# A change to a kernel

A Trainium2 kernel in raw Bass. Each change is traced through the code before it is run; then its result is given, and at the end why.

## The inputs

From the reference program:

~~~python
kernel_name = 'mk_hybrid_d2_jaxref_r8_0ae144'
~~~

The reference program's inputs, by name, type and shape:

~~~text
L0_attn_a_hidden_states: float32 [8, 256, 256]
L0_attn_a_Wq: float32 [2048, 256]
L0_attn_a_Wk: float32 [2048, 256]
L0_attn_a_Wv: float32 [2048, 256]
L0_attn_a_Wg: float32 [2048, 256]
L0_attn_a_Wo: float32 [256, 2048]
L0_attn_a_Ws1: float32 [16, 256]
L0_attn_a_Ws2: float32 [1024, 16]
L0_attn_a_bs2: float32 [1024]
L0_attn_a_g_norm_weight: float32 [128]
L0_attn_b_norm_w: float32 [256]
L0_attn_b_in_proj_w: float32 [3072, 256]
L0_attn_b_in_proj_b: float32 [3072]
L0_attn_b_conv_w: float32 [1536, 1, 4]
L0_attn_b_conv_b: float32 [1536]
L0_attn_b_x_proj_w: float32 [3096, 1536]
L0_attn_b_x_proj_b: float32 [3096]
L0_attn_b_A_log: float32 [24]
L0_attn_b_log2_alpha_base: float32 [24]
L0_attn_b_log2_beta: float32 [24]
L0_attn_b_surprise_ema: float32 [24]
L0_attn_b_out_proj_w: float32 [256, 1536]
L0_attn_b_out_proj_b: float32 [256]
L0_attn_b_res_gate: float32 [1]
L0_ffn_w_gate_up: float32 [2048, 256]
L0_ffn_w_proj: float32 [256, 1024]
L1_attn_a_qkv: float32 [256, 768]
L1_attn_a_o_proj: float32 [256, 256]
L1_attn_a_gamma: float32 [256]
L1_attn_a_beta: float32 [256]
L1_attn_b_w_q: float32 [256, 2048]
L1_attn_b_w_kv: float32 [256, 1024]
L1_attn_b_w_dense: float32 [2048, 256]
L1_ffn_gate_w: float32 [64, 256]
L1_ffn_w1: float32 [64, 176, 256]
L1_ffn_w2: float32 [64, 256, 176]
L1_ffn_w3: float32 [64, 176, 256]
L1_ffn_sw1: float32 [352, 256]
L1_ffn_sw2: float32 [256, 352]
L1_ffn_sw3: float32 [352, 256]
~~~

## The kernel

This version passes the check below. Parts that the changes do not touch are left out, as marked.

~~~python
from contextlib import ExitStack
import concourse.bass as bass
from concourse import mybir
F32 = mybir.dt.float32
BF16 = mybir.dt.bfloat16
F32R = mybir.dt.float32r
U32 = mybir.dt.uint32
I32 = mybir.dt.int32
ALU = mybir.AluOpType
ACT = mybir.ActivationFunctionType
AX = mybir.AxisListType
P = 128
BATCH, SEQ, D = 8, 256, 256
TILES = BATCH * SEQ // P
# ... lines 15 to 20 left out
class Steps:
    def __init__(self, engine, sem):
        self.engine, self.sem, self.base, self.n, self.first = engine, sem, 0, 0, 0
    def mark(self, instruction):
        instruction.then_inc(self.sem, 1)
        self.n += 1
        return self.n
    def wait(self, n):
        self.engine.wait_ge(self.sem, self.base + n)
    def done(self, instruction):
        self.wait(self.mark(instruction))
# ... lines 32 to 60 left out
        self.nc, self.layer, self.stack, self.sems = nc, layer, ExitStack(), []
# ... lines 62 to 68 left out
    def sb(self, name, shape, dt=F32):
        return self.stack.enter_context(self.nc.sbuf_tensor(f"{self.layer}_{name}", shape, dt))
    def ps(self, name, shape, dt=F32):
        return self.stack.enter_context(self.nc.psum_tensor(f"{self.layer}_{name}", shape, dt))
    def sem(self, name):
        self.sems.append(self.nc.alloc_semaphore(name=f"{self.layer}_{name}"))
        return self.sems[-1]
# ... lines 76 to 78 left out
        self.hidden, self.add, self.y_added = hidden, add, y_added
        self.rounds, self.tiles, self.chunks = rounds, tiles, chunks
# ... lines 81 to 84 left out
        self.ident = s.sb("ident", [P, P])
# ... lines 86 to 89 left out
def setup_block(nc, g, a, x_in, load=None):
    with Scope(nc, "setup") as s:
        loaded, made, own = s.sem("x_loaded"), s.sem("constants_made"), s.sem("pool_steps")
        with nc.Block() as block:
            @block.sync
            def _(sp):
                for h in range(4):
                    t = slice(h * TILES // 4, (h + 1) * TILES // 4)
                    sp.dma_start(g.x[:, t, :], x_in.rearrange("b (u p) d -> p (b u) d", p=P)[:, t, :]).then_inc(loaded, 16)
                sp.dma_start(g.ssm_norm_w[:], a["norm_wT"]).then_inc(loaded, 16)
                sp.dma_start(g.gamma[:], a["gammaT"]).then_inc(loaded, 16)
                sp.dma_start(g.beta[:], a["betaT"]).then_inc(loaded, 16)
                if load:
                    load(sp)
                sp.wait_ge(loaded, 7 * 16)
            @block.gpsimd
            def _(pool):
                st = Steps(pool, own)
                st.mark(nc.gpsimd.memset(g.ones[:], 1.0))
                st.mark(nc.gpsimd.memset(g.ident[:], 0.0))
                st.done(nc.gpsimd.memset(g.minus_half[:], -0.5))
                nc.gpsimd.affine_select(out=g.ident[:], in_=g.ident[:], compare_op=ALU.not_equal, fill=1.0,
                                        base=0, pattern=[[-1, P]], channel_multiplier=1).then_inc(made, 1)
                nc.gpsimd.affine_select(out=g.upper[:], in_=g.ones[:], compare_op=ALU.is_ge, fill=0.0,
                                        base=0, pattern=[[1, P]], channel_multiplier=-1).then_inc(made, 1)
                pool.wait_ge(made, 2)
NT = TILES // 2
# ... lines 117 to 122 stand in the diff
        xr = None if keep is not None else [s.sb(f"xr{i}", [P, D]) for i in range(ring)]
# ... lines 124 to 130 stand in the diff
            return keep[:, t, :] if keep is not None else xr[t % ring][:]
        with nc.Block() as block:
            @block.sync
            def _(sp):
                if load:
                    load(sp)
            @block.vector
            def _(dve):
                st = Steps(dve, dve_steps)
# ... lines 140 to 143 left out
                def variance(h):
# ... lines 145 to 156 left out
                    V.tensor_scalar(mean[:, c], mean[:, c], 0.5, None, ALU.mult).then_inc(var_ready, 1)
                def apply(h):
                    r = both if second is not None else rstd
                    dve.wait_ge(rstd_ready, h + 1)
                    for t in range(h * NT, (h + 1) * NT):
                        if keep is None:
                            wait(dve, turned, t - ring + 1)
                        V.tensor_scalar(normed(t), g.x[:, t, :], mean[:, t:t + 1], r[:, t:t + 1],
                                        ALU.subtract, ALU.mult).then_inc(xr_ready, 1)
                collect(0)
                variance(0)
                collect(1)
# ... lines 169 to 174 stand in the diff
                    make(pool)
                st = Steps(pool, pool_steps)
                G = nc.gpsimd
                half = g.minus_half[:, 0:NT]
                def scales(h):
                    c = slice(h * NT, (h + 1) * NT)
                    pool.wait_ge(var_ready, h + 1)
                    if second is None:
                        G.tensor_tensor(rstd[:, c], ve[:, c], half, ALU.pow).then_inc(rstd_ready, 1)
                        return
                    st.done(G.tensor_tensor(rstd[:, c], ve[:, c], half, ALU.pow))
                    st.done(G.tensor_tensor(ratio[:, c], rstd[:, c], rstd[:, c], ALU.mult))
                    st.done(G.tensor_tensor(ratio[:, c], ratio[:, c], shift[:, c], ALU.mult))
                    st.done(G.tensor_scalar(ratio[:, c], ratio[:, c], second, None, ALU.add))
                    st.done(G.tensor_tensor(rstd2[:, c], ratio[:, c], half, ALU.pow))
                    G.tensor_tensor(both[:, c], rstd[:, c], rstd2[:, c], ALU.mult).then_inc(rstd_ready, 1)
# ... lines 191 to 203 stand in the diff
                    pe.wait_ge(xr_ready, t + 1)
                    wait(pe, stored, (t - ring + 1) * KD)
                    for k in range(KD):
                        last = nc.tensor.transpose(ps[t % ring][:, k, :], normed(t)[:, k * P:(k + 1) * P], g.ident[:])
                    last.then_inc(turned, 1)
            @block.scalar
            def _(act):
                for t in range(TILES):
                    act.wait_ge(turned, t + 1)
                    if scale is None:
                        nc.scalar.activation(g.xT[:, :, t * P:(t + 1) * P], ps[t % ring][:], ACT.Copy).then_inc(stored, KD)
                        continue
                    for k in range(KD):
                        nc.scalar.activation(g.xT[:, k, t * P:(t + 1) * P], ps[t % ring][:, k, :], ACT.Identity,
                                             scale=scale[:, k:k + 1],
                                             bias=0.0 if bias is None else bias[:, k:k + 1]).then_inc(stored, 1)
                act.wait_ge(stored, TILES * KD)
def wait(engine, sem, value):
    if not (isinstance(value, int) and value <= 0):
        engine.wait_ge(sem, value)
# ... lines 224 to 228 left out
HA, DA, MA = 16, 128, 64
PAIRS = HA // 2
CLAMP = 32.0
PAIR_W = 2 * 4 * DA
def attn_a_layer(nc, g, a):
    with Scope(nc, "attn_a") as s:
        w = [s.sb(f"w_{n}", [P, 2, KD, PAIR_W], F32R) for n in ("high", "low")]
        wo = s.sb("w_out", [P, HA, D])
# ... lines 237 to 246 left out
        def load(sp):
            sp.dma_start(ws1[:], a["ws1T"].rearrange("(k p) n -> p k n", p=P)).then_inc(small, 16)
            sp.dma_start(ws2[:], a["ws2b"]).then_inc(small, 16)
            sp.dma_start(gw[:], a["L0_attn_a_g_norm_weight"].rearrange("(p a) -> p a", a=1)).then_inc(small, 16)
            sp.dma_start(cos[:].rearrange("p c t -> p (c t)"), a["rope_cos"]).then_inc(small, 16)
            sp.dma_start(sin[:].rearrange("p c t -> p (c t)"), a["rope_sin"]).then_inc(small, 16)
            sp.dma_start(wo[:], a["woT"].rearrange("(h p) n -> p h n", p=P)).then_inc(small, 16)
            sp.dma_start(w_first[:], a["w_qkvg"][:, 0:PAIR_W].rearrange("(k p) n -> p k n", p=P)).then_inc(big, 16)
# ... lines 255 to 260 left out
    ps = [s.ps(f"ps{i}", [P, 512]) for i in range(2)]
    masked, s1_ready, s1_kept, done = (s.sem(n) for n in ("masked", "s1_ready", "s1_kept", "scaled"))
    with nc.Block() as block:
        @block.gpsimd
        def _(pool):
            nc.gpsimd.memset(s1[:], 1.0).then_inc(masked, 1)
            for i in range(2):
                for j in range(3):
                    nc.gpsimd.tensor_copy(tri[:, i, j, :], (g.ones if j == 1 else g.upper)[:]).then_inc(masked, 1)
        @block.vector
        def _(dve):
            dve.wait_ge(masked, 7)
            nc.vector.tensor_scalar(stri[:], tri[:], DA ** -0.5, None, ALU.mult).then_inc(done, 1)
            dve.wait_ge(small, 96)
            nc.vector.tensor_scalar(wo[:], wo[:], gw[:], 0.5, ALU.mult, ALU.mult).then_inc(done, 1)
            dve.wait_ge(big, 16)
            nc.vector.tensor_copy(w[0][:, 0], w_first[:]).then_inc(done, 1)
            dve.wait_ge(done, 3)
            nc.vector.tensor_tensor(w[1][:, 0], w_first[:], w[0][:, 0], ALU.subtract).then_inc(done, 1)
            dve.wait_ge(done, 4)
        @block.tensor
        def _(pe):
            pe.wait_ge(small, 96)
            for c in range(4):
                if c >= 2:
                    pe.wait_ge(s1_kept, c - 1)
                for k in range(KD):
                    last = nc.tensor.matmul(ps[c % 2][0:16, :], ws1[:, k, :], g.xT[:, k, c * 512:(c + 1) * 512],
                                            start=(k == 0), stop=(k == KD - 1))
                last.then_inc(s1_ready, 1)
        @block.scalar
        def _(act):
            act.wait_ge(masked, 7)
            for c in range(4):
                act.wait_ge(s1_ready, c + 1)
                nc.scalar.activation(s1[0:16, c * 512:(c + 1) * 512], ps[c % 2][0:16, :], ACT.Copy).then_inc(s1_kept, 1)
            act.wait_ge(s1_kept, 4)
def attn_a_block(nc, g, a, s, w, wo, ws2, s1, cos, sin, tri, stri):
    two = range(2)
    def ring(name, n, shape, dt=F32):
# ... lines 301 to 307 left out
    turned, crossed = ring("rope_a", 2, [P, 2, SEQ]), ring("rope_b", 2, [P, 2, SEQ])
    qT, kT = ring("qT", 2, [P, 2, SEQ]), ring("kT", 2, [P, 2, SEQ])
    at, w2 = s.sb("at", [P, 2, 3, P]), s.sb("w2", [P, 2, 3, P])
    okz, ex, exz, qv = (s.sb(n, [P, TPB, 2, MA]) for n in ("okz", "ex", "exz", "qv"))
    qvT = ring("qvT", 2, [P, SEQ])
    og, on, sqo = (s.sb(n, [P, 2, TPB, DA]) for n in ("og", "on", "sqo"))
# ... lines 314 to 328 left out
        s.sem(n) for n in ("slots_out", "q_out", "k_out", "vg_out", "sc_out", "ok_out", "sums_out", "esT_out", "qvT_out",
                           "w2_out", "o_out", "ogT_out", "y_out"))
    clipped, q_roped, k_roped, gs_kept, sc_masked, nmax_ready, enz_ready, qv_ready, w2_masked, og_ready, y_added = (
        s.sem(n) for n in ("clipped", "q_roped", "k_roped", "gs_kept", "sc_masked", "nmax_ready", "enz_ready", "qv_ready",
                           "w2_masked", "og_ready", "y_added"))
    es_ready, vg_kept, esT_kept, ex_ready, qvT_kept, oss_ready, ogT_kept = (
        s.sem(n) for n in ("es_ready", "vg_kept", "esT_kept", "ex_ready", "qvT_kept", "oss_ready", "ogT_kept"))
    on_ready, eps_set, osse_ready, rstd_ready, dve_steps = (s.sem(n) for n in ("on_ready", "eps_set", "osse_ready", "rstd_ready", "dve_steps"))
# ... lines 337 to 342 left out
    with nc.Block() as block:
        @block.sync
        def _(sp):
            for c in range((PAIRS - 1) * CHUNKS):
                wait(sp, w_low, c - 1)
                at_ = PAIR_W + c * P
                sp.dma_start(stage[c % 2][:], a["w_qkvg"][:, at_:at_ + P].rearrange("(k p) n -> p k n", p=P)).then_inc(w_staged[c % 2], 16)
# ... lines 350 to 668 left out
        def _(pool):
            G = nc.gpsimd
            def split_w(c):
# ... lines 672 to 675 left out
                G.tensor_copy(high, stage[c % 2][:]).then_inc(w_high, 1)
                pool.wait_ge(w_high, c + 1)
                G.tensor_tensor(low, stage[c % 2][:], high, ALU.subtract).then_inc(w_low, 1)
            def step(n, front, mid, late, last_):
                if late:
                    r = n - 1
                    pool.wait_ge(oss_ready, r + 1)
                    G.tensor_tensor(osse[:], oss[:], eps_o[:], ALU.add).then_inc(osse_ready, 1)
                    pool.wait_ge(osse_ready, r + 1)
                    wait(pool, og_ready, r)
                    G.tensor_tensor(orstd[:], osse[:], minus_half, ALU.pow).then_inc(rstd_ready, 1)
                if front and n + 1 < (PAIRS - 1) * CHUNKS:
                    split_w(n + 1)
            G.memset(eps_o[:], EPS_LN).then_inc(eps_set, 1)
            pool.wait_ge(eps_set, 1)
# ... lines 691 to 713 stand in the diff
            return t[:].unsqueeze(2).to_broadcast([P, per, GROUP])
# ... lines 715 to 789 stand in the diff
    rounds = TOKENS // NT
    two = range(2)
    with Scope(nc, layer) as s:
# ... lines 793 to 801 left out
        (x_high, x_low, gateup_ready, tanh_ready, h_ready, high_ready, squared, low_ready, summed, ss_ready, ss_copied,
         inv_ready, y_ready, dve_steps) = (s.sem(n) for n in (
             "x_high_ready", "x_low_ready", "gateup_ready", "tanh_ready", "h_ready", "high_ready", "squared",
             "low_ready", "summed", "ss_ready", "ss_copied", "inv_ready", "y_ready", "dve_steps"))
        y_added = [s.sem(f"y_added{i}") for i in two]
        with nc.Block() as block:
# ... lines 808 to 815 stand in the diff
                        if j == 0:
                            pe.wait_ge(x_low, m + 1)
                        wait(pe, h_ready, m * CH + j - 1)
                        for bank, at in ((gate[j % 2], j * P), (up[j % 2], H_FF + j * P)):
                            for k in range(KD):
                                for part in (xh, xl):
                                    last = mm(bank[:], guT[:, k, at:at + P], part[:, k, ds(m * NT, NT)],
                                              start=(k == 0 and part is xh), stop=(k == KD - 1 and part is xl))
                        last.then_inc(gateup_ready, 1)
                    def sum_squares():
                        pe.wait_ge(summed, (n + 1) * (CH - 1))
# ... lines 827 to 847 left out
            def _(act):
                for c in range(rounds):
                    nc.scalar.activation(xh[:, :, c * NT:(c + 1) * NT], g.xT[:, :, c * NT:(c + 1) * NT], ACT.Copy).then_inc(x_high, 1)
                def round_(n, p, back, front):
# ... lines 852 to 854 left out
                    for j in range(CH + 1):
# ... lines 856 to 859 left out
                        if j >= 1:
# ... lines 861 to 863 left out
                            nc.scalar.activation(hh[q][:, j - 1, :], h[(j - 1) % 2][:], ACT.Copy).then_inc(high_ready, 1)
                            wait(act, summed, m * (CH - 1) + (max(j - 3, 1) if j >= 3 else 0))
# ... lines 866 to 868 left out
            def _(pool):
                def round_(n, p, back, front):
                    m, q = n + 1, 1 - p
                    for j in range(CH):
                        if front and j:
# ... lines 874 to 876 left out
                            else:
                                pool.wait_ge(summed, m * (CH - 1) + j - 1)
                            nc.gpsimd.tensor_tensor(acc[q][:], sq[0][:] if j == 1 else acc[q][:], sq[j % 2][:], ALU.add).then_inc(summed, 1)
                        if back and j == 3:
                            pool.wait_ge(ss_copied, n + 1)
                            for i in two:
# ... lines 883 to 888 stand in the diff
                V = nc.vector
                for c in range(rounds):
                    dve.wait_ge(x_high, c + 1)
                    V.tensor_tensor(xl[:, :, c * NT:(c + 1) * NT], g.xT[:, :, c * NT:(c + 1) * NT],
                                    xh[:, :, c * NT:(c + 1) * NT], ALU.subtract).then_inc(x_low, 1)
                def round_(n, p, back, front):
                    m, q = n + 1, 1 - p
                    for j in range(CH + 1):
                        if back and j == 3:
                            dve.wait_ge(ss_ready, n + 1)
                            wait(dve, inv_ready, n)
                            V.tensor_scalar(ssum[:], ss[:], 1.0 / H_FF, 4 * EPS_F32, ALU.mult, ALU.add).then_inc(ss_copied, 1)
# ... lines 901 to 914 left out
                        if front and j >= 1:
# ... lines 916 to 918 left out
                            V.tensor_tensor(hl[q][:, j - 1, :], h[(j - 1) % 2][:], hh[q][:, j - 1, :],
                                            ALU.subtract).then_inc(low_ready, 1)
# ... lines 921 to 923 left out
HM, DM, SM = 24, 64, 64
# ... lines 925 to 928 left out
HT, HTILES = HB * SEQ, HB * TPB
# ... lines 930 to 943 left out
def conv_block(nc, g, a, s, xm, half):
    two = range(2)
    PAD = 3
    NT = 512
# ... lines 948 to 956 left out
    ps = [[s.ps(f"ps{i}{t}", [P, NT]) for t in two] for i in two]
# ... lines 958 to 960 left out
    dve_steps = s.sem("dve_steps")
    with nc.Block() as block:
        @block.sync
        def _(sp):
            for c in range(CM):
                if c == 1:
                    sp.dma_start(bias[:], a["in_bxT"]).then_inc(small, 16)
                    sp.dma_start(cw[:], a["conv_wT"].rearrange("(c p) n -> p c n", p=P)).then_inc(small, 16)
                    sp.dma_start(cb[:], a["conv_bT"]).then_inc(small, 16)
                wait(sp, ps_out, 2 * (c - RW) + 2)
                sp.dma_start(w[c % RW][:].rearrange("p k n -> p (k n)"),
                             a["in_wx"][c].rearrange("p k n -> p (k n)")).then_inc(w_loaded[c % RW], 16)
        @block.tensor
        def _(pe):
            for c in range(CM):
                pe.wait_ge(w_loaded[c % RW], 16 * (c // RW + 1))
                for t in two:
                    wait(pe, ps_kept, 2 * (c - 2) + t + 1)
                    at = half * HT + t * NT
                    for k in range(KD):
                        last = nc.tensor.matmul(ps[c % 2][t][:], w[c % RW][:, k, :], g.xT[:, k, at:at + NT],
                                                start=(k == 0), stop=(k == KD - 1))
                    last.then_inc(ps_out, 1)
# ... lines 984 to 1014 left out
        def _(pool):
            for i in two:
                nc.gpsimd.memset(xp[i][:, :, 0:PAD], 0.0).then_inc(padded, 1)
# ... lines 1018 to 1052 left out
def surprise_block(nc, g, a, s, xm, surprise, ab):
    M2 = 2 * HM
    NT = 512
# ... lines 1056 to 1064 left out
    ps = [s.ps(f"ps{i}", [M2, NT]) for i in range(2)]
    T = s.ps("T", [P, 8, M2])
    loaded, out, kept, turned, turned_kept, e_ready, steps = (s.sem(n) for n in (
# ... lines 1068 to 1070 left out
    with nc.Block() as block:
        @block.sync
        def _(sp):
            sp.wait_ge(zeroed, 1)
            sp.dma_start(w[:, :, 0:HM], a["xw_dt"].rearrange("(c p) n -> p c n", p=P)).then_inc(loaded, 16)
            sp.dma_start(w[:, :, HM:M2], a["head_mean"].rearrange("(c p) n -> p c n", p=P)).then_inc(loaded, 16)
            sp.dma_start(b[0:HM, :], a["xb_dt"]).then_inc(loaded, 16)
            for i, n in enumerate(("A_log", "log2_alpha_base", "log2_beta", "surprise_ema")):
                sp.dma_start(hv[:, i, :], bcast(a[f"L0_attn_b_{n}"], HM)).then_inc(loaded, 16)
        @block.gpsimd
        def _(pool):
            nc.gpsimd.memset(b[:], 0.0).then_inc(zeroed, 1)
# ... lines 1083 to 1113 left out
        def _(dve):
# ... lines 1115 to 1131 left out
            dt, mean = dm[:, :, 0:HM], dm[:, :, HM:M2]
# ... lines 1133 to 1142 left out
def scan_block(nc, g, a, s, xm, surprise, ab, half):
    two = range(2)
# ... lines 1145 to 1149 left out
    ow = s.sb("w_out", [P, 2, D])
# ... lines 1151 to 1188 left out
    dve_steps, act_steps, pool_steps = s.sem("dve_steps"), s.sem("act_steps"), s.sem("pool_steps")
# ... lines 1190 to 1204 left out
    with nc.Block() as block:
        @block.sync
        def _(sp):
# ... lines 1208 to 1212 left out
            def load_pair(c):
                wait(sp, z_out, (c - 1) * HB + 1)
                wait(sp, o_out, (c - 1) * HB)
                at = ds(c % 2, 1)
# ... lines 1217 to 1232 left out
        def _(pool):
            G = nc.gpsimd
# ... lines 1235 to 1279 left out
        def _(pe):
            mm, tr = nc.tensor.matmul, nc.tensor.transpose
            pe.wait_ge(loaded, 5 * 16)
            def round_(n, p, tail, back, front, split):
# ... lines 1284 to 1357 left out
                def part(chunks):
# ... lines 1359 to 1490 left out
def small_attn_layer(nc, g, a):
    with Scope(nc, "small") as s:
# ... lines 1493 to 1495 left out
        loaded, made = s.sem("loaded"), s.sem("made")
        def load(sp):
            sp.dma_start(wqkv[:], a["L1_attn_a_qkv"].rearrange("(k p) n -> p k n", p=P)).then_inc(loaded, 16)
            sp.dma_start(wo[:], a["L1_attn_a_o_proj"].rearrange("(k p) n -> p k n", p=P)).then_inc(loaded, 16)
        def make(pool):
# ... lines 1501 to 1506 left out
def small_attn_block(nc, g, s, wqkv, wo, neg, loaded, made):
    two = range(2)
# ... lines 1509 to 1528 left out
    dve_steps, act_steps = s.sem("dve_steps"), s.sem("act_steps")
    rounds = BATCH // 2
    with nc.Block() as block:
        @block.gpsimd
        def _(pool):
            def round_(r):
                for u in two:
                    pool.wait_ge(v_out[u], r)
                    nc.gpsimd.tensor_copy(xc[u][:], g.xT[:, :, ds((r * 2 + u) * SEQ, SEQ)]).then_inc(x_copied[u], 1)
            round_(0)
            with pool.Fori(1, rounds) as r:
                round_(r)
# ... lines 1541 to 1624 left out
        def _(dve):
# ... lines 1626 to 1628 left out
            def round_(r):
                st.enter(r, 2 * 4 + 2 * 2)
                for u in two:
# ... lines 1632 to 1636 left out
                    V.tensor_reduce(nmax[u][:, 1:2], sm[u][:, 1:3, :], AX.XY, ALU.max, negate=True).then_inc(max_ready[u], 1)
# ... lines 1638 to 1649 left out
                round_(r)
            for u in two:
                dve.wait_ge(y_added[u], rounds)
NE, TOPK, CAP, HE = 64, 6, 128, 176
# ... lines 1654 to 1660 stand in the diff
        weights = ExpertWeights(nc, a, s)
        with Scope(nc, f"{layer}_first") as f:
            xn = f.sb("xn", [P, TILES, D + NE])
# ... lines 1664 to 1670 stand in the diff
    def __init__(self, nc, a, s):
        self.nc, self.a = nc, a
        self.w13 = [s.sb(f"w13_{i}", [P, KD, 2 * HE]) for i in range(WEIGHTS)]
        self.w2 = [s.sb(f"w2_{i}", [W2_ROWS, 2, D]) for i in range(WEIGHTS)]
        self.loaded = [s.sem(f"w_loaded{i}") for i in range(WEIGHTS)]
    def load(self, e):
        i = e % WEIGHTS
        self.nc.sync.dma_start(self.w13[i][:].rearrange("p k n -> p (k n)"), self.a["w13T"][e]).then_inc(self.loaded[i], 16)
        self.nc.sync.dma_start(self.w2[i][:].rearrange("p k n -> p (k n)"), self.a["w2T"][e]).then_inc(self.loaded[i], 16)
def route_block(nc, g, a, layer, xn, xn_rows, x_rows, idx, weights):
    U = TILES // 2
    two = range(2)
    with Scope(nc, layer) as s:
# ... lines 1684 to 1697 left out
        (loaded, pads, made, scores_ready, stored, logits_out, max_ready, exp_ready, mask_ready, mask_turned, val_ready,
         found_ready, moved, merged_ready, merged_turned, idx_ready) = (s.sem(n) for n in (
             "loaded", "pads", "made", "scores_ready", "stored", "logits_out", "max_ready", "exp_ready", "mask_ready",
             "mask_turned", "val_ready", "found_ready", "moved", "merged_ready", "merged_turned", "idx_ready"))
        dve_steps = s.sem("dve_steps")
        shared = shared_expert(nc, g, a, f"{layer}_shared", s)
        with nc.Block() as block:
# ... lines 1705 to 1721 left out
            def _(pool):
                G = nc.gpsimd
                G.memset(zrow[:], 0.0).then_inc(made, 1)
                for r in two:
                    pool.wait_ge(made, r + 1)
                    G.iota(order[r * NE:(r + 1) * NE, :], pattern=[[-1, U * P]], base=TOKENS - r * U * P, channel_multiplier=0,
                           allow_small_or_imprecise_dtypes=True).then_inc(made, 1)
                pool.wait_ge(made, 3)
                G.iota(slot[:], pattern=[[0, 1]], base=0, channel_multiplier=1,
                       allow_small_or_imprecise_dtypes=True).then_inc(made, 1)
# ... lines 1732 to 1853 left out
def shared_expert(nc, g, a, layer, s):
    NT = 512
# ... lines 1856 to 1865 left out
    loaded, silu_ready, gateup_ready, tanh_ready, h_ready, y_ready, y_added = (s.sem(f"shared_{n}") for n in (
        "loaded", "silu_ready", "gateup_ready", "tanh_ready", "h_ready", "y_ready", "y_added"))
# ... lines 1868 to 1870 left out
        for c, (at, m) in enumerate(parts):
            sp.dma_start(w2[0:m, c, :], a["sw2T"][at:at + m, :]).then_inc(loaded, 16)
    def gate_up(pe, c, j):
        at, size = parts[j]
# ... lines 1875 to 1886 left out
        for j, (at, size) in enumerate(parts):
# ... lines 1888 to 1890 left out
    def tanh(act, c, j):
        at, size = parts[j]
# ... lines 1893 to 1896 left out
    def hidden(dve, c, j):
        at, size = parts[j]
# ... lines 1899 to 1913 left out
def experts_block(nc, g, a, layer, xn_rows, idx, x_rows, weights):
    GATHERED, OUTS = 8, 4
    two = range(2)
    HH = HE // 2
    with Scope(nc, layer) as s:
# ... lines 1919 to 1926 left out
        X = [s.ps(f"X{u}", [P, KD, P]) for u in two]
        H = [s.ps(f"H{u}", [P, 2 * HE]) for u in two]
        W = [s.ps(f"W{u}", [P, 2, P]) for u in two]
        Yp = [s.ps(f"Y{u}", [P, D]) for u in two]
        gathered = [s.sem(f"gathered{i}") for i in range(GATHERED)]
        stored = [s.sem(f"stored{i}") for i in range(OUTS)]
        x_out, x_kept, h_out, th_ready, hh_ready, w_out, w_kept, y_out, y_kept, x_moved, dve_steps = (
            s.sem(n) for n in ("x_out", "x_kept", "h_out", "th_ready", "hh_ready", "w_out", "w_kept",
                               "y_out", "y_kept", "x_moved", "dve_steps"))
        with nc.Block() as block:
            @block.sync
            def _(sp):
                sp.dma_start(x_rows[0][0:TOKENS, :].rearrange("(t p) d -> p t d", p=P), g.x[:]).then_inc(x_moved, 16)
                for e in range(WEIGHTS, NE):
                    sp.wait_ge(y_out, e - WEIGHTS + 1)
                    weights.load(e)
                for i in range(OUTS):
                    sp.wait_ge(stored[i], 16 * (NE // OUTS))
# ... lines 1945 to 2007 left out
            def _(act):
# ... lines 2009 to 2017 left out
                def keep_h(e):
                    act.wait_ge(w_out, e + 1)
                    wait(act, y_out, e - 1)
                    F(hT[e % 2][:], W[e % 2][0:HH], ACT.Copy).then_inc(w_kept, 1)
# ... lines 2022 to 2031 left out
            def _(dve):
                st = Steps(dve, dve_steps)
                V = nc.vector
                def hidden(e):
# ... lines 2036 to 2038 left out
                    wait(dve, w_out, e - 1)
                    V.tensor_tensor(hh[e % 2][:], sg[e % 2][:], H[e % 2][:, HE:2 * HE], ALU.mult).then_inc(hh_ready, 1)
                def gated(e):
                    dve.wait_ge(y_out, e + 1)
                    wait(dve, stored[e % OUTS], 16 * (e // OUTS))
                    V.tensor_scalar(out[e % OUTS][:], Yp[e % 2][:], xe[e % GATHERED][:, D + e:D + e + 1], 0.5,
                                    ALU.mult, ALU.mult).then_inc(y_kept, 1)
                hidden(0)
                for e in range(NE + 1):
                    if e + 1 < NE:
# ... lines 2049 to 2059 stand in the diff
            def _(sp):
                for q in range(4):
# ... lines 2062 to 2075 stand in the diff
    with Scope(nc, "gqa") as s:
        wq = s.sb("w_q", [P, KD, NG, HPG * DG])
        wkv = s.sb("w_kv", [P, KD, 2, NG * DG])
        wd = s.sb("w_dense", [P, HG, D])
        neg = s.sb("causal", [P, P], BF16)
        idb = s.sb("ident_bf16", [P, P], BF16)
        loaded, made = s.sem("loaded"), s.sem("made")
        def load(sp):
            for k in range(KD):
                sp.dma_start(wq[:, k], a["L1_attn_b_w_q"][k * P:(k + 1) * P, :].rearrange("p (g n) -> p g n", g=NG)).then_inc(loaded, 16)
                for half in range(2):
                    sp.dma_start(wkv[:, k, half], a["L1_attn_b_w_kv"][k * P:(k + 1) * P, half * NG * DG:(half + 1) * NG * DG]
                                 ).then_inc(loaded, 16)
            sp.dma_start(wd[:], a["L1_attn_b_w_dense"].rearrange("(h p) n -> p h n", p=P)).then_inc(loaded, 16)
        def make(pool):
# ... lines 2091 to 2094 left out
            nc.gpsimd.tensor_copy(idb[:], g.ident[:]).then_inc(made, 1)
        norm_block(nc, g, "gqa", load=load, make=make)
        gqa_block(nc, g, s, wq, wkv, wd, neg, idb, loaded, made)
def gqa_block(nc, g, s, wq, wkv, wd, neg, idb, loaded, made):
    two, heads = range(2), range(HPG)
# ... lines 2100 to 2121 left out
    dve_steps, act_steps = s.sem("dve_steps"), s.sem("act_steps")
# ... lines 2123 to 2126 left out
    with nc.Block() as block:
        @block.tensor
        def _(pe):
# ... lines 2130 to 2132 left out
            def round_(n, back, front):
# ... lines 2134 to 2137 left out
                def project_q(j):
# ... lines 2139 to 2141 left out
                    for h in two:
                        at = (2 * j + h) * DG
# ... lines 2144 to 2185 left out
                def context(h):
                    pe.wait_ge(pT_kept[h], n + 1)
                    vb, at = v[(n // NG) % 2], n % NG
# ... lines 2189 to 2291 left out
        def _(dve):
# ... lines 2293 to 2299 left out
            def round_(n, back, front):
                if not back:
                    return
                def row_max(h):
                    dve.wait_ge(s_out[h], n + 1)
                    st.mark(V.tensor_reduce(nmax[h][:, 0:1], M[h][:, 0, :], AX.X, ALU.max, negate=True))
                    V.tensor_reduce(nmax[h][:, 1:2], M[h][:, 1:3, :], AX.XY, ALU.max, negate=True).then_inc(max_ready[h], 1)
# ... lines 2307 to 2329 left out
        def _(pool):
            for b in range(BATCH):
                x, to = g.xT[:, :, b * SEQ:(b + 1) * SEQ], xc[b % 2]
                wait(pool, k_out, (b - 1) * NG)
                nc.gpsimd.tensor_copy(to[0][:], x).then_inc(x_high, 1)
# ... lines 2335 to 2349 stand in the diff
        if "L0_attn_a" not in layers:
            setup_block(nc, g, a, a["L0_attn_a_hidden_states"])
        xn_rows = nc.dram_tensor("xn_rows", (TOKENS + CAP, D + NE), F32).ap()
        sums = [nc.dram_tensor(f"x_rows{i}", (TOKENS + CAP, D), F32).ap() for i in range(SUMS)]
        if "L0_attn_a" in layers:
            attn_a_layer(nc, g, a)
        whole = [(c * P, P) for c in range(H_FF // P)]
        gu_rows = nc.dram_tensor("ternary_gate_up", (P, KD * 2 * H_FF), F32).ap()
        wp_rows = nc.dram_tensor("ternary_proj", (P, H_FF // P * D), F32).ap()
        for layer in ("L0_ffn", "L0_attn_b", "L0_ffn2"):
            if layer not in layers:
                continue
            if layer == "L0_attn_b":
                ssm_layer(nc, g, a)
                continue
# ... lines 2365 to 2382 stand in the diff
            moe_layer(nc, g, a, "moe1", (xn_rows, sums))
# ... lines 2384 to 2397 stand in the diff
    out = {}
    def take(name):
        return a.pop(name)
    wq, wk = (take(f"L0_attn_a_{n}").reshape(PAIRS, 2, 2, DA // 2, D).transpose(0, 2, 1, 3, 4).reshape(PAIRS, 2 * DA, D)
              for n in ("Wq", "Wk"))
    wv, wg = (take(f"L0_attn_a_{n}").reshape(PAIRS, 2 * DA, D) for n in ("Wv", "Wg"))
    out["w_qkvg"] = np.concatenate([wq, wk, wv, wg], axis=1).reshape(HA * 4 * DA, D).T
# ... lines 2405 to 2407 left out
    pos = np.arange(SEQ, dtype=np.float32)
# ... lines 2409 to 2455 left out
~~~

## The check

Each version is built for the chip and then run in the instruction-level simulator with its race detector on. The run must end, and the outputs must be finite and agree with the reference within bounds. A version can fail by a data race, a semaphore race, a deadlock, NaN or inf, wrong values, a read of memory that it has not written, or a refusal by the build. The simulator fills memory that was never written with NaN and refuses most reads of bytes that still belong to an earlier tile.

## Change 1, to the kernel above

~~~diff
--- before.py
+++ after.py
@@ -117,6 +117,7 @@
 def norm_block(nc, g, layer, second=None, scale=None, bias=None, residual=False, keep=None, load=None, make=None):
     halves = range(2)
     ring = 4
+    POOL_TILES = 6
     with Scope(nc, f"{layer}_norm") as s:
         stats = s.sb("stats", [P, TILES, 6])
         work = s.sb("work", [P, 9, TILES])
@@ -124,7 +125,7 @@
         ps = [s.ps(f"ps{i}", [P, KD, P]) for i in range(ring)]
         stats_ready, dve_steps = s.sem("stats_ready"), s.sem("dve_steps")
         var_ready, rstd_ready, pool_steps = s.sem("var_ready"), s.sem("rstd_ready"), s.sem("pool_steps")
-        xr_ready, turned, stored, added = (s.sem(n) for n in ("xr_ready", "turned", "stored", "added"))
+        xr_ready, turned, stored, kept_ready, added = (s.sem(n) for n in ("xr_ready", "turned", "stored", "kept_ready", "added"))
         mean, ve, rstd, ratio, rstd2, both, shift = (work[:, i, :] for i in range(7))
         tmp, tmp2 = work[:, 7, :], work[:, 8, :]
         def normed(t):
@@ -169,6 +170,13 @@
                 variance(1)
                 apply(0)
                 apply(1)
+                if residual:
+                    dve.wait_ge(kept_ready, 2)
+                    for t in range(POOL_TILES, TILES):
+                        dve.wait_ge(xr_ready, t + 1)
+                        V.tensor_scalar(g.x[:, t, :], g.x[:, t, :], ratio[:, t:t + 1], shift[:, t:t + 1],
+                                        ALU.mult, ALU.subtract).then_inc(added, 1)
+                    dve.wait_ge(added, TILES)
             @block.gpsimd
             def _(pool):
                 if make:
@@ -191,13 +199,14 @@
                 for h in halves:
                     scales(h)
                 if residual:
-                    st.mark(G.tensor_tensor(shift, mean, rstd, ALU.mult))
-                    st.done(G.tensor_scalar(ratio, rstd, 1.0, None, ALU.add))
-                    for t in range(TILES):
+                    G.tensor_tensor(shift, mean, rstd, ALU.mult).then_inc(kept_ready, 1)
+                    G.tensor_scalar(ratio, rstd, 1.0, None, ALU.add).then_inc(kept_ready, 1)
+                    pool.wait_ge(kept_ready, 2)
+                    for t in range(POOL_TILES):
                         pool.wait_ge(xr_ready, t + 1)
                         G.tensor_scalar(g.x[:, t, :], g.x[:, t, :], ratio[:, t:t + 1], shift[:, t:t + 1],
                                         ALU.mult, ALU.subtract).then_inc(added, 1)
-                    pool.wait_ge(added, TILES)
+                    pool.wait_ge(added, POOL_TILES)
             @block.tensor
             def _(pe):
                 for t in range(TILES):
@@ -691,23 +700,29 @@
             run(step)
 H_FF = 4 * D
 GROUP = 64
-def ternary_block(nc, g, layer, w_in, groups, rows, wT):
-    width = w_in.shape[1]
-    W = rows * width
+def ternary_block(nc, g, layer, w_gate_up, w_proj, guT, wpT):
+    rows = H_FF // (2 * P)
+    W = rows * D
+    assert W == H_FF
     per = W // GROUP
-    KW = width // P
+    whole = [(w_gate_up[i * rows * P:(i + 1) * rows * P, :].rearrange("(u p) n -> p u n", p=P), rows,
+              guT[:, :, i * rows * P:(i + 1) * rows * P].rearrange("p k (u n) -> p u k n", u=rows)) for i in range(2 * H_FF // (rows * P))]
+    whole += [(w_proj[i * P:(i + 1) * P, :].rearrange("(u p) n -> p u n", p=P), 1,
+               wpT[:, :, i * P:(i + 1) * P].rearrange("p k (u n) -> p u k n", u=1)) for i in range(D // P)]
+    groups = len(whole)
     two = range(2)
     with Scope(nc, layer) as s:
-        w32, wb, pos, sign, hat = ([s.sb(f"{n}{i}", [P, W], dt) for i in two] for n, dt in (
-            ("w32_", F32), ("wb", BF16), ("magnitude", F32), ("sign", F32), ("hat", F32)))
+        w32 = [s.sb(f"w32_{i}", [P, W]) for i in range(3)]
+        wb, pos, sign, hat = ([s.sb(f"{n}{i}", [P, W], dt) for i in two] for n, dt in (
+            ("wb", BF16), ("magnitude", F32), ("sign", F32), ("hat", F32)))
         mag, scl32, thr = ([s.sb(f"{n}{i}", [P, per]) for i in two] for n in ("mag", "scl32_", "thr"))
         scl = [s.sb(f"scl{i}", [P, per], BF16) for i in two]
         diff, wq = ([s.sb(f"{n}{i}", [P, W], BF16) for i in two] for n in ("diff", "wq"))
         w_out = [s.sb(f"w_out{i}", [P, W]) for i in two]
         ps = [s.ps(f"ps{i}", [P, W]) for i in two]
-        loaded, cast, abs_ready, hat_ready, signed, quantised, out_ready, turned, stored = ([s.sem(f"{n}{i}") for i in two] for n in (
-            "loaded", "cast", "abs_ready", "hat_ready", "signed", "quantised", "out_ready", "turned", "stored"))
-        steps = s.sem("dve_steps")
+        loaded = [s.sem(f"loaded{i}") for i in range(3)]
+        cast, abs_ready, sign_ready, hat_ready, quantised, out_ready, turned, stored, steps = (s.sem(n) for n in (
+            "cast", "abs_ready", "sign_ready", "hat_ready", "quantised", "out_ready", "turned", "stored", "dve_steps"))
         def grouped(t):
             return t[:].rearrange("p (a c) -> p a c", c=GROUP)
         def spread(t):
@@ -715,75 +730,64 @@
         with nc.Block() as block:
             @block.sync
             def _(sp):
-                for r in range(groups):
-                    i = r % 2
-                    wait(sp, cast[i], r // 2)
-                    sp.dma_start(w32[i][:].rearrange("p (u n) -> p u n", u=rows),
-                                 w_in[r * rows * P:(r + 1) * rows * P, :].rearrange("(u p) n -> p u n", p=P)).then_inc(loaded[i], 16)
+                for r, (source, u, _) in enumerate(whole):
+                    wait(sp, cast, r - 2)
+                    sp.dma_start(w32[r % 3][:].rearrange("p (u n) -> p u n", u=u), source).then_inc(loaded[r % 3], 16)
             @block.scalar
             def _(act):
                 F = nc.scalar.activation
-                for r in range(groups + 1):
-                    i, c = r % 2, r // 2
-                    if r < groups:
-                        act.wait_ge(cast[i], c + 1)
-                        wait(act, hat_ready[i], c)
-                        F(pos[i][:], wb[i][:], ACT.Abs).then_inc(abs_ready[i], 1)
-                        wait(act, signed[i], c)
-                        F(sign[i][:], wb[i][:], ACT.Sign).then_inc(abs_ready[i], 1)
+                def keep(r):
+                    _, u, to = whole[r]
+                    act.wait_ge(turned, r + 1)
+                    F(to, ps[r % 2][:].rearrange("p (u k n) -> p u k n", u=u, n=P), ACT.Copy).then_inc(stored, 1)
+                def start(r):
+                    i = r % 2
+                    act.wait_ge(loaded[r % 3], (r // 3 + 1) * 16)
+                    wait(act, quantised, r - 1)
+                    F(wb[i][:], w32[r % 3][:], ACT.Copy).then_inc(cast, 1)
+                    act.wait_ge(cast, r + 1)
+                    wait(act, hat_ready, r - 1)
+                    F(pos[i][:], wb[i][:], ACT.Abs).then_inc(abs_ready, 1)
+                    F(sign[i][:], wb[i][:], ACT.Sign).then_inc(sign_ready, 1)
+                start(0)
+                for r in range(groups):
+                    if r + 1 < groups:
+                        start(r + 1)
+                    act.wait_ge(quantised, r + 1)
+                    wait(act, turned, r - 1)
+                    F(w_out[r % 2][:], wq[r % 2][:], ACT.Copy).then_inc(out_ready, 1)
                     if r >= 1:
-                        j, c = (r - 1) % 2, (r - 1) // 2
-                        act.wait_ge(quantised[j], c + 1)
-                        wait(act, turned[j], c)
-                        F(w_out[j][:], wq[j][:], ACT.Copy).then_inc(out_ready[j], 1)
-                        act.wait_ge(turned[j], c + 1)
-                        F(wT[:, :, (r - 1) * rows * P:r * rows * P].rearrange("p k (u n) -> p u k n", u=rows),
-                          ps[j][:].rearrange("p (u k n) -> p u k n", u=rows, k=KW), ACT.Copy).then_inc(stored[j], 1)
-                for i in two:
-                    wait(act, stored[i], (groups + 1 - i) // 2)
-            @block.gpsimd
-            def _(pool):
-                for r in range(groups):
-                    i, c = r % 2, r // 2
-                    pool.wait_ge(hat_ready[i], c + 1)
-                    pool.wait_ge(abs_ready[i], 2 * c + 2)
-                    nc.gpsimd.tensor_tensor(hat[i][:], hat[i][:], sign[i][:], ALU.mult).then_inc(signed[i], 1)
+                        keep(r - 1)
+                keep(groups - 1)
+                act.wait_ge(stored, groups)
             @block.vector
             def _(dve):
                 st = Steps(dve, steps)
                 V = nc.vector
-                for r in range(groups + 1):
-                    i, c = r % 2, r // 2
-                    if r < groups:
-                        dve.wait_ge(loaded[i], (c + 1) * 16)
-                        wait(dve, quantised[i], c)
-                        wait(dve, abs_ready[i], 2 * c)
-                        V.tensor_copy(wb[i][:], w32[i][:]).then_inc(cast[i], 1)
-                    if r >= 1:
-                        j, d = (r - 1) % 2, (r - 1) // 2
-                        dve.wait_ge(signed[j], d + 1)
-                        st.done(V.tensor_tensor(diff[j][:], hat[j][:], wb[j][:], ALU.subtract))
-                        wait(dve, out_ready[j], d)
-                        V.tensor_tensor(wq[j][:], wb[j][:], diff[j][:], ALU.add).then_inc(quantised[j], 1)
-                    if r < groups:
-                        dve.wait_ge(abs_ready[i], 2 * c + 1)
-                        st.done(V.tensor_reduce(mag[i][:], grouped(pos[i]), AX.X, ALU.add))
-                        st.done(V.tensor_scalar(scl[i][:], mag[i][:], 1.0 / GROUP, 1e-8, ALU.mult, ALU.max))
-                        st.mark(V.tensor_scalar(scl32[i][:], scl[i][:], 1.0, None, ALU.mult))
-                        st.done(V.tensor_scalar(thr[i][:], scl[i][:], 0.5 + 2.0 ** -9, None, ALU.mult))
-                        wait(dve, signed[i], c)
-                        st.done(V.tensor_tensor(grouped(hat[i]), grouped(pos[i]), spread(thr[i]), ALU.is_gt))
-                        V.tensor_tensor(grouped(hat[i]), grouped(hat[i]), spread(scl32[i]), ALU.mult).then_inc(hat_ready[i], 1)
+                for r in range(groups):
+                    i = r % 2
+                    dve.wait_ge(abs_ready, r + 1)
+                    st.done(V.tensor_reduce(mag[i][:], grouped(pos[i]), AX.X, ALU.add))
+                    st.done(V.tensor_scalar(scl[i][:], mag[i][:], 1.0 / GROUP, 1e-8, ALU.mult, ALU.max))
+                    st.mark(V.tensor_scalar(scl32[i][:], scl[i][:], 1.0, None, ALU.mult))
+                    st.done(V.tensor_scalar(thr[i][:], scl[i][:], 0.5 + 2.0 ** -9, None, ALU.mult))
+                    st.done(V.tensor_tensor(grouped(hat[i]), grouped(pos[i]), spread(thr[i]), ALU.is_gt))
+                    st.done(V.tensor_tensor(grouped(hat[i]), grouped(hat[i]), spread(scl32[i]), ALU.mult))
+                    dve.wait_ge(sign_ready, r + 1)
+                    V.tensor_tensor(hat[i][:], hat[i][:], sign[i][:], ALU.mult).then_inc(hat_ready, 1)
+                    dve.wait_ge(hat_ready, r + 1)
+                    st.done(V.tensor_tensor(diff[i][:], hat[i][:], wb[i][:], ALU.subtract))
+                    wait(dve, out_ready, r - 1)
+                    V.tensor_tensor(wq[i][:], wb[i][:], diff[i][:], ALU.add).then_inc(quantised, 1)
             @block.tensor
             def _(pe):
                 for r in range(groups):
-                    i, c = r % 2, r // 2
-                    pe.wait_ge(out_ready[i], c + 1)
-                    wait(pe, stored[i], c)
+                    pe.wait_ge(out_ready, r + 1)
+                    wait(pe, stored, r - 1)
                     for k in range(W // P):
-                        last = nc.tensor.transpose(ps[i][:, k * P:(k + 1) * P], w_out[i][:, k * P:(k + 1) * P], g.ident[:])
-                    last.then_inc(turned[i], 1)
-def ternary_ffn_block(nc, g, layer, guT, wpT, reloaded=None):
+                        last = nc.tensor.transpose(ps[r % 2][:, k * P:(k + 1) * P], w_out[r % 2][:, k * P:(k + 1) * P], g.ident[:])
+                    last.then_inc(turned, 1)
+def ternary_ffn_block(nc, g, layer, guT, wpT, moved, again):
     NT = 512
     CH = H_FF // P
     NU = NT // P
@@ -808,8 +812,8 @@
             @block.tensor
             def _(pe):
                 mm = nc.tensor.matmul
-                if reloaded is not None:
-                    pe.wait_ge(reloaded, 32)
+                if again:
+                    pe.wait_ge(moved, 32)
                 def round_(n, p, back, front):
                     m, q = n + 1, 1 - p
                     def gate_up(j):
@@ -883,6 +887,7 @@
                                 wait(pool, y_added[i], n * 2)
                             nc.gpsimd.tensor_tensor(inv[:], ssum[:], g.minus_half[:, 0:NU], ALU.pow).then_inc(inv_ready, 1)
                 pipelined(pool, rounds, round_)
+                pool.wait_ge(moved, 32)
             @block.vector
             def _(dve):
                 st = Steps(dve, dve_steps)
@@ -1654,7 +1659,7 @@
 HS = 2 * HE
 TOKENS = BATCH * SEQ
 SUMS = 2
-def moe_layer(nc, g, a, layer, dram):
+def moe_layer(nc, g, a, layer, dram, out=None):
     xn_rows, x_rows = dram
     with Scope(nc, layer) as s:
         idx = s.sb("token_of_slot", [P, NE], U32)
@@ -1664,7 +1669,7 @@
             norm_block(nc, g, layer, keep=xn[:, :, 0:D])
             route_block(nc, g, a, f"{layer}_route", xn, xn_rows, x_rows, idx, weights)
         experts_block(nc, g, a, f"{layer}_exp", xn_rows, idx, x_rows, weights)
-        sum_block(nc, g, f"{layer}_sum", x_rows)
+        sum_block(nc, g, f"{layer}_sum", x_rows, out)
 WEIGHTS = 16
 W2_ROWS = 96
 class ExpertWeights:
@@ -2049,11 +2054,11 @@
                         hidden(e + 1)
                     if e >= 1:
                         gated(e - 1)
-def sum_block(nc, g, layer, x_rows):
+def sum_block(nc, g, layer, x_rows, out=None):
     QT = TILES // 4
     with Scope(nc, layer) as s:
         part = [s.sb(f"part{i}", [P, TILES, D]) for i in range(SUMS - 1)]
-        loaded, steps = s.sem("loaded"), s.sem("dve_steps")
+        summed, stored = s.sem("summed"), s.sem("stored")
         loaded = [s.sem(f"loaded{q}") for q in range(4)]
         with nc.Block() as block:
             @block.sync
@@ -2062,14 +2067,21 @@
                     for to, rows in zip([g.x] + part, x_rows):
                         sp.dma_start(to[:, q * QT:(q + 1) * QT, :],
                                      rows[q * QT * P:(q + 1) * QT * P, :].rearrange("(t p) d -> p t d", p=P)).then_inc(loaded[q], 16)
+                if out is not None:
+                    tiles = out.rearrange("b (u p) d -> p (b u) d", p=P)
+                    for q in range(4):
+                        sp.wait_ge(summed, (q + 1) * (SUMS - 1))
+                        sp.dma_start(tiles[:, q * QT:(q + 1) * QT, :], g.x[:, q * QT:(q + 1) * QT, :]).then_inc(stored, 16)
+                    sp.wait_ge(stored, 16 * 4)
+                sp.wait_ge(summed, 4 * (SUMS - 1))
             @block.vector
             def _(dve):
-                st = Steps(dve, steps)
                 for q in range(4):
                     dve.wait_ge(loaded[q], 16 * SUMS)
                     for i in range(SUMS - 1):
+                        wait(dve, summed, q * (SUMS - 1) + i if i else 0)
                         at = slice(q * QT, (q + 1) * QT)
-                        st.done(nc.vector.tensor_tensor(g.x[:, at, :], g.x[:, at, :], part[i][:, at, :], ALU.add))
+                        nc.vector.tensor_tensor(g.x[:, at, :], g.x[:, at, :], part[i][:, at, :], ALU.add).then_inc(summed, 1)
 HG, NG, DG = 16, 4, 128
 HPG = HG // NG
 def gqa_layer(nc, g, a):
@@ -2335,15 +2347,6 @@
                 pool.wait_ge(x_high, b + 1)
                 nc.gpsimd.tensor_tensor(to[1][:], x, to[0][:], ALU.subtract).then_inc(x_split, 1)
 LAYERS = ("L0_attn_a", "L0_ffn", "L0_attn_b", "L0_ffn2", "L1_attn_a", "L1_ffn", "L1_attn_b", "L1_ffn2")
-def keep_block(nc, layer, tiles, rows):
-    with Scope(nc, layer) as s:
-        moved = s.sem("moved")
-        with nc.Block() as block:
-            @block.sync
-            def _(sp):
-                for t, r in zip(tiles, rows):
-                    sp.dma_start(r, t[:].rearrange("p a c -> p (a c)").bitcast(F32)).then_inc(moved, 16)
-                sp.wait_ge(moved, 32)
 def build(nc, a, out, layers=LAYERS):
     with Scope(nc, "all") as s:
         g = Shared(s)
@@ -2365,18 +2368,18 @@
             with Scope(nc, f"{layer}_weights") as f:
                 guT = f.sb("guT", [P, KD, 2 * H_FF], F32R)
                 wpT = f.sb("wpT", [P, H_FF // P, D], F32R)
-                reloaded, load = f.sem("reloaded"), None
-                if layer == "L0_ffn2" and "L0_ffn" in layers:
-                    def load(pool):
-                        for t, r in zip((guT, wpT), (gu_rows, wp_rows)):
-                            pool.dma_start(t[:].rearrange("p a c -> p (a c)"), r).then_inc(reloaded, 16)
-                else:
-                    ternary_block(nc, g, f"{layer}_quant_gu", a["L0_ffn_w_gate_up"], 4, H_FF // (2 * P), guT)
-                    ternary_block(nc, g, f"{layer}_quant_p", a["L0_ffn_w_proj"], D // P, 1, wpT)
-                    if layer == "L0_ffn":
-                        keep_block(nc, f"{layer}_keep", (guT, wpT), (gu_rows, wp_rows))
-                norm_block(nc, g, layer, make=load)
-                ternary_ffn_block(nc, g, layer, guT, wpT, reloaded if load else None)
+                moved = f.sem("weights_moved")
+                again = layer == "L0_ffn2" and "L0_ffn" in layers
+                def reload(pool):
+                    for t, r in zip((guT, wpT), (gu_rows, wp_rows)):
+                        pool.dma_start(t[:].rearrange("p a c -> p (a c)"), r).then_inc(moved, 16)
+                def keep(pool):
+                    for t, r in zip((guT, wpT), (gu_rows, wp_rows)):
+                        pool.dma_start(r, t[:].rearrange("p a c -> p (a c)")).then_inc(moved, 16)
+                if not again:
+                    ternary_block(nc, g, f"{layer}_quant", a["L0_ffn_w_gate_up"], a["L0_ffn_w_proj"], guT, wpT)
+                norm_block(nc, g, layer, make=reload if again else keep)
+                ternary_ffn_block(nc, g, layer, guT, wpT, moved, again)
         if "L1_attn_a" in layers:
             small_attn_layer(nc, g, a)
         if "L1_ffn" in layers:
@@ -2384,14 +2387,7 @@
         if "L1_attn_b" in layers:
             gqa_layer(nc, g, a)
         if "L1_ffn2" in layers:
-            moe_layer(nc, g, a, "moe2", (xn_rows, sums))
-        with Scope(nc, "end") as e:
-            stored = e.sem("stored")
-            with nc.Block() as block:
-                @block.sync
-                def _(sp):
-                    sp.dma_start(out.rearrange("b (u p) d -> p (b u) d", p=P), g.x[:]).then_inc(stored, 16)
-                    sp.wait_ge(stored, 16)
+            moe_layer(nc, g, a, "moe2", (xn_rows, sums), out)
 def lay_out(inputs):
     import numpy as np
     a = {k: np.asarray(v) for k, v in inputs.items()}
~~~

### Trace

1. The diff, in order.
- `norm_block`: adds `POOL_TILES = 6` and the semaphore `kept_ready`. The residual update of `g.x` is split, tiles 0-5 on Pool and 6-15 on Vector. Both halves increment `added`. Vector waits for 16, Pool for 6.
- `ternary_block`: two calls become one over `whole`. `w32` gets 3 buffers, semaphores other than `loaded` become single counters, and Pool's work moves to Vector and the cast to Scalar.
- `ternary_ffn_block`: takes `moved, again`. PE waits only when `again`; Pool waits for 32 at the end.
- `moe_layer` and `sum_block`: take `out`, use `summed` and `stored`, and store quarters directly.
- `keep_block` and the end block go. `build` issues the weight save or reload from Pool as `make`.

2. Residual operands. Pool writes `shift` and `ratio`, each with `.then_inc(kept_ready, 1)`. Both engines wait for 2, which is the whole count, so both arrays have landed. In `scales`, every step that reads the old `shift` or `ratio` ends in `st.done` before these writes. Vector reads `mean` and `r`, and neither is rewritten. The operands are ordered.

3. Residual update of `g.x`. Does tile t get overwritten while `apply` still reads it? Tile 6 on Vector waits `xr_ready` >= 7, and that counter is raised only by Vector's `apply`, tile by tile. Tile 15 waits for 16. Pool's tile 0 waits for 1 and tile 5 for 6. PE reads `normed(t)`, which is `xr` in this mode, not `g.x`. The slices 0-5 and 6-15 are disjoint, and the [P,1] scalars are fp32 in SBUF. The data accesses close on these waits.

4. The counter `added`. Pool raises it 6 times and Vector 10 times, total 16. `dve.wait_ge(added, TILES)` asks for all 16, so exactly one set of increments meets it. `pool.wait_ge(added, POOL_TILES)` asks for 6 out of 16. Which six?
- Vector starts its loop once `kept_ready` is 2 and `xr_ready` reaches 7. Pool starts tile 0 after the same `kept_ready`. Nothing orders Pool's six against Vector's ten.
- On one schedule Pool's tiles 0-5 supply the 6. On another, Pool has completed 3 and Vector tiles 6-8 supply the rest, so the wait passes with Pool's tiles 3-5 unfinished.
- In the old code all 16 increments came from Pool and its wait was for 16.
- No line makes Vector wait for Pool's sixth increment before its own first. The wait can be met by different increments, which is a semaphore race whatever the values do. Vector's wait for 16 still protects the data at the block's end, but does not make Pool's wait unambiguous.

5. Is this branch run? `residual` is False in the printed calls (`"gqa"`, the moe layer, the ffn layers). The calls in `ssm_layer` and other omitted code are not printed. The parameter, with `second`, `scale` and `bias`, serves only such calls, so a residual call is likely but not shown.

6. Ternary shapes. `rows = 1024 // 256 = 4` and W = 1024. `whole` has 2048 // 512 = 4 gate/up entries and 256 // 128 = 2 projection entries, so `groups` is 6. Entry 0 source is [P, 4, 256] and the target `p u k n` is 4, 2, 128. Entry 4 source is [P, 1, 1024] and the target is 1, 8, 128. The PSUM view gives k = 2 and k = 8, matching. `w32` grows by 4 KiB per partition, which is small. Each transpose writes 128 fp32 inside one bank.

7. Ternary loads. SP at r=3 waits `cast` >= 1, and group 0 read `w32[0]`. At r=5 it waits for 3, and group 2 read `w32[2]`. `loaded[0]` is waited at 16, then 32. DMA 3 goes out after cast 0, which followed the first 16, so two DMAs never share the count in flight.

8. Scalar side. `start(2)` waits `quantised` >= 1 before rewriting `wb[0]`, and `hat_ready` >= 1 before `pos[0]` and `sign[0]`; group 0's multiply by `sign` raised that. `w_out[0]` at r=2 waits `turned` >= 1. `keep(r-1)` waits `turned` >= r. At the end `keep(5)` waits for 6 and `stored` reaches 6.

9. Vector side. `hat` is multiplied only after `sign_ready`, and the result is read only after `hat_ready` >= r+1. Could `diff[0]` at r=2 be overwritten while the group 0 add reads it? Vector waited `abs_ready` >= 3, raised after Scalar's wait `quantised` >= 1, which that add supplies. `wq[0]` at r=2 waits `out_ready` >= 1. PE at r=2 waits `stored` >= 1 before `ps[0]`.

10. Deadlock in ternary. First trip: `start(0)`, `start(1)` need nothing from Vector. Vector finishes group 0, Scalar emits `w_out`, PE turns it. Middle: `start(3)` at r=2 needs `quantised` 2, which Scalar already met at r=1. Last: no start, then two keeps. Every wait points to earlier work.

11. `moved`. The save is two Pool-issued DMAs, total 32, after the ternary block has waited `stored` >= 6. The source is float32r and the destination F32. The Trainium skill's DMA page says a float32r source is read as float32; a cast is permitted from GpSimd anyway. The reload is guarded by PE's wait for 32. The save overlaps only reads of `guT` and `wpT`, and Pool waits for 32 before their scope closes, so the later reload finds the rows written. One `moved` exists per layer scope, and every wait takes its full count.

12. `sum_block`. `SUMS - 1` is 1. Vector raises `summed` 1 to 4 in order, and SP waits q+1 before storing quarter q, then `stored` >= 64, all four DMAs. Without `out`, SP still waits `summed` >= 4. The old `st.done` waits are replaced by these. The removed end block's store is covered in `moe2`.

13. Weighing. Ternary, weight movement and sums all close. The open fault is `pool.wait_ge(added, POOL_TILES)`, with 16 increments from two unordered engines. The ambiguity is in the program itself, so a race detector should report it at the first residual norm. The values should stay right and nothing should hang. The reservation is that the residual call is not printed. Forecast: a semaphore race.

Verdict before the run: it fails with a semaphore race (chance of passing: 14 in 100).

### Result

The version failed with a semaphore race.

~~~text
SemaphoreRace: Pool (I-15373) waits for semaphore $109 ssm_norm_added >= 6, which can be met by Pool (I-15246) (incremented it to 1), Pool (I-15248) (incremented it to 2), Pool (I-15250) (incremented it to 3), Pool (I-15252) (incremented it to 4), Pool (I-15254) (incremented it to 5), Pool (I-15256) (incremented it to 6) and also by DVE (I-15196) (incremented it to 7), DVE (I-15198) (incremented it to 8), DVE (I-15200) (incremented it to 9), DVE (I-15202) (incremented it to 10), DVE (I-15204) (incremented it to 11), DVE (I-15206) (incremented it to 12), DVE (I-15208) (incremented it to 13), DVE (I-15210) (incremented it to 14), DVE (I-15212) (incremented it to 15), DVE (I-15214) (incremented it to 16): on hardware the wait may pass after either.
~~~

## Trying a fix

Step 4 found this fault: `ssm_norm_added` >= 6 on Pool can be met by Pool's six increments or by DVE's ten, up to 16. A repair must make Pool's wait count every increment; `TILES` does so without another semaphore. No other printed wait shares this slip.

~~~diff
--- before.py
+++ after.py
@@ -207,5 +207,5 @@
                         G.tensor_scalar(g.x[:, t, :], g.x[:, t, :], ratio[:, t:t + 1], shift[:, t:t + 1],
                                         ALU.mult, ALU.subtract).then_inc(added, 1)
-                    pool.wait_ge(added, POOL_TILES)
+                    pool.wait_ge(added, TILES)
             @block.tensor
             def _(pe):
~~~

Both engines now wait for 16, the sum of six and ten, so no increment is left uncounted. Vector's ten updates need only `kept_ready` and `xr_ready`, neither of which follows Pool's last wait, so no cycle arises. No memory or semaphore is added. The remaining risk is a second fault in the rewritten ternary, weight or sum code that this message hid; the trace's counts there close on reading, so a pass is likely. Chance of passing: 86 in 100.

The patched version passed the check.

The run reports no race once both engines wait for all 16; it was not made on a chip. The patch cures the fault: no increment falls outside either wait. It gives up Pool's leave to end on its own six, though Vector's wait already took all 16. Tiles 0-5 and 6-15 stay split, and no other place needs mending. Making Pool's wait count every increment was not the only repair, as the try says it must be: a semaphore of its own for each engine, or Vector's increments ordered after Pool's six, would also remove the race.

## Why change 1 failed

The rule: where a wait asks for part of a count that rises by equal increments, an increment it did not count must be ordered after the wait, or after the increments that it counted. The rule stands behind the message; here Vector's increments were ordered after neither. Before the change Pool alone raised `added`, and its wait for `TILES` took every increment.

On a chip the data are likely safe. Pool's own wait could pass early, but it is the last line of its block, and `dve.wait_ge(added, TILES)` takes all 16. That rests on the block's end joining the engines, which the first kernel also needs, since there only Pool waits for `added`. The join itself is not printed, and no chip run exists.

The trace in hindsight. The forecast was right, and step 4 decided it.

Step 5 rested on left-out lines, since no printed call passes `residual`; the name `ssm_norm_added` settles that the branch is run. Step 3 took "`normed(t)`, which is `xr` in this mode" on an unprinted call; the result does not settle it directly. The patched version keeps the ternary, weight-moving and sum code that steps 6 to 12 closed, so the simulator found no fault there.

To carry over. When a loop that signals one semaphore is split over two engines, check every wait below the combined total: unless the increments that it does not count are ordered after it or after those that it counts, wait for the combined total or give each engine its own semaphore, even if another wait for the total protects the data.
